# A change to a kernel

A Trainium2 kernel in Tile. Each change is traced through the code before it is run; then its result is given, and at the end why.

## The inputs

From the reference program:

~~~python
kernel_name = 'mk_conv_attn_hybrid_d2_conv_nchw256_a6ef21'
~~~

The reference program's inputs, by name, type and shape:

~~~text
x: float32 [4, 256, 64, 64]
L0_conv_Wq: float32 [256, 256]
L0_conv_bq: float32 [256]
L0_conv_Wk: float32 [256, 256]
L0_conv_bk: float32 [256]
L0_conv_Wv: float32 [256, 256]
L0_conv_bv: float32 [256]
L0_conv_Wo: float32 [256, 256]
L0_conv_bo: float32 [256]
L1_attn_Wp: float32 [128, 256]
L1_attn_bp: float32 [128]
L1_attn_Wg: float32 [1, 128]
L1_ffn_router_w: float32 [8, 256]
L1_ffn_w1: float32 [8, 256, 256]
L1_ffn_b1: float32 [8, 256]
L1_ffn_w2: float32 [8, 256, 256]
L1_ffn_b2: float32 [8, 256]
~~~

## The kernel

This version passes the check below. Parts that the changes do not touch are left out, as marked.

~~~python
from contextlib import ExitStack
import concourse.bass as bass
import concourse.tile as tile
from concourse import mybir
from concourse.masks import make_identity
from concourse._compat import with_exitstack
FP = mybir.dt.float32
AF = mybir.ActivationFunctionType
ALU = mybir.AluOpType
AX = mybir.AxisListType
PSUM = bass.MemoryType.PSUM
P = 128
NEG = -1.0e30
def steps(*gens):
    for g in gens:
        yield from g
@with_exitstack
def hybrid_block_kernel(ctx: ExitStack, tc: tile.TileContext, ins: dict, out: bass.AP):
    nc = tc.nc
    x = ins["x"]
    B, C, HW = x.shape
    W = 64
    NC = C // P
    TB = 512
    NT = TB // P
    NBI = HW // TB
    NB = B * NBI
    E = ins["w1b"].shape[0]
    WIN = 64
    GRP = C // 32
    SCALE = float(C) ** -0.5
    XBUFS = 3
    TBUFS = 4
    XW = TB + 2 * W
    AHEAD = NBI
# ... lines 36 to 48 stand in the diff
    xp = ctx.enter_context(tc.tile_pool(name="xp", bufs=XBUFS))
    xtp = ctx.enter_context(tc.tile_pool(name="xtp", bufs=TBUFS))
    vp = ctx.enter_context(tc.tile_pool(name="vp", bufs=3))
    w1p = ctx.enter_context(tc.tile_pool(name="w1p", bufs=1))
    w2p = ctx.enter_context(tc.tile_pool(name="w2p", bufs=2))
# ... lines 54 to 60 stand in the diff
    ps_s = ctx.enter_context(tc.tile_pool(name="ps_s", bufs=3, space=PSUM))
    xt, xT = {}, {}
    def load_x(g):
        if g >= NB:
            return
        b, i = divmod(g, NBI)
        t = xp.tile([P, NC, XW], FP, tag="x", name=f"x_{g}")
        lo, hi = max(0, i * TB - W), min(HW, i * TB + TB + W)
        at = lo - (i * TB - W)
        nc.sync.dma_start(
            t[:, :, at : at + hi - lo], x[b, :, lo:hi].rearrange("(c p) n -> p c n", p=P)
        )
        xt[g] = t
    def load_xT(g):
        if g >= NB:
            return
        b, i = divmod(g, NBI)
        t = xtp.tile([P, NT, C], FP, tag="xT", name=f"xT_{g}")
        nc.sync.dma_start(
            t, ins["xT"][b, i * TB : (i + 1) * TB, :].rearrange("(t p) c -> p t c", p=P)
        )
        xT[g] = t
    stats = {}
    def channel_stats(g):
        if g >= NB:
            return
        b, i = divmod(g, NBI)
        pool, tag = (xtp, "xT") if g < NBI and g % 3 else (xsp, "xs")
        t = pool.tile([P, NC, TB], FP, tag=tag, name=f"xs_{g}")
        nc.sync.dma_start(
            t, x[b, :, i * TB : (i + 1) * TB].rearrange("(c p) n -> p c n", p=P)
        )
        if i == 0:
            stats[b] = w2p.tile([P, NC, NBI, 6], FP, tag="stats", name=f"stats_{b}")
        for c in range(NC):
            nc.vector.bn_stats(stats[b][:, c, i, :], t[:, c, :])
    for g in range(NBI):
# ... lines 98 to 100 left out
    def load_const(name, shape, src):
        t = const.tile(shape, FP, tag=name, name=name)
        nc.scalar.dma_start(t, src)
        return t
    def proj_w(*names):
        t = w2p.tile([P, len(names), NC, C], FP, tag="back", name=names[0])
        for n, name in enumerate(names):
            nc.scalar.dma_start(t[:, n], ins[name].rearrange("(c p) o -> p c o", p=P))
# ... lines 109 to 111 left out
    bq, bk, bv = (load_const(n, [P, NC], ins[n]) for n in ("bq", "bk", "bv"))
    outb = const.tile([P, C], FP, tag="outb", name="outb")
    nc.scalar.dma_start(outb, ins["bo"].partition_broadcast(P))
    A = ins["WpT"].shape[1]
    wpr = const.tile([P, NC, A + E], FP, tag="wpr", name="wpr")
    nc.scalar.dma_start(wpr[:, :, 0:A], ins["WpT"].rearrange("(c p) a -> p c a", p=P))
    nc.scalar.dma_start(wpr[:, :, A:], ins["rwT"].rearrange("(c p) e -> p c e", p=P))
    bp = load_const("bp", [P, A], ins["bp"].partition_broadcast(P))
    wg = load_const("wg", [P, A], ins["wg"].partition_broadcast(P))
    F1 = NC * C
    w1b = const.tile([P, E, F1 + NC], FP, tag="w1b", name="w1b")
    w2 = const.tile([P, E, NC, C], FP, tag="w2", name="w2")
    b2b = const.tile([P, E, C], FP, tag="b2b", name="b2b")
    def load_experts():
        nc.sync.dma_start(w1b, ins["w1b"].rearrange("e p n -> p e n"))
        for e in range(E):
            nc.sync.dma_start(w2[:, e], ins["w2"][e].rearrange("(c p) f -> p c f", p=P))
        nc.sync.dma_start(b2b, ins["b2"].partition_broadcast(P))
    ident = const.tile([P, P], FP, tag="ident", name="ident")
    make_identity(nc, ident)
    nhalf = const.tile([P, 4], FP, tag="nhalf", name="nhalf")
    nc.gpsimd.memset(nhalf, -0.5)
    gavg = const.tile([P, P], FP, tag="gavg", name="gavg")
    nc.gpsimd.memset(gavg, 1.0 / GRP)
    gview = gavg.rearrange("p (j k) -> p j k", k=GRP)
    nc.gpsimd.affine_select(
        out=gview, in_=gview, compare_op=ALU.is_ge, fill=0.0,
        base=0, pattern=[[-GRP, P // GRP], [0, GRP]], channel_multiplier=1,
    )
    nc.gpsimd.affine_select(
        out=gview, in_=gview, compare_op=ALU.is_ge, fill=0.0,
        base=GRP - 1, pattern=[[GRP, P // GRP], [0, GRP]], channel_multiplier=-1,
    )
    NK = 4 * W
    mask = const.tile([P, NK], FP, tag="mask", name="mask")
    nc.gpsimd.memset(mask, NEG)
    pads = const.tile([P, 3], FP, tag="pads", name="pads")
    nc.gpsimd.memset(pads, NEG)
    for r in range(2):
        part = mask[r * W : (r + 1) * W]
        near = part[:, r * W : (r + 3) * W].rearrange("p (a w) -> p a w", w=W)
        nc.gpsimd.memset(near, 0.0)
        for sign in (1, -1):
            nc.gpsimd.affine_select(
                out=near, in_=near, compare_op=ALU.is_ge, fill=NEG,
                base=1, pattern=[[0, 3], [-sign, W]], channel_multiplier=sign,
            )
        for edge in (0, W - 1):
            nc.gpsimd.affine_select(
                out=pads[r * W : (r + 1) * W], in_=pads[r * W : (r + 1) * W],
                compare_op=ALU.not_equal, fill=0.0,
                base=-edge, pattern=[[0, 3]], channel_multiplier=1,
            )
    logits = []
    for n in range(4):
        t = const.tile([P, NK + 3], FP, tag=f"logits_{n}", name=f"logits_{n}")
        nc.gpsimd.tensor_copy(t[:, NK:], pads)
        logits.append(t)
    band = const.tile([P, P], FP, tag="band", name="band")
    nc.gpsimd.memset(band, 1.0)
    nc.gpsimd.affine_select(
        out=band, in_=band, compare_op=ALU.is_ge, fill=0.0,
        base=0, pattern=[[1, P]], channel_multiplier=-1,
    )
    nc.gpsimd.affine_select(
        out=band, in_=band, compare_op=ALU.is_ge, fill=0.0,
        base=WIN - 1, pattern=[[-1, P]], channel_multiplier=1,
    )
    bandp = const.tile([P, P], FP, tag="bandp", name="bandp")
    nc.gpsimd.memset(bandp, 1.0)
    nc.gpsimd.affine_select(
        out=bandp, in_=bandp, compare_op=ALU.is_ge, fill=0.0,
        base=WIN - 1 - P, pattern=[[-1, P]], channel_multiplier=1,
    )
    before_ = const.tile([P, P], FP, tag="before", name="before")
    nc.gpsimd.memset(before_, 1.0)
    nc.gpsimd.affine_select(
        out=before_, in_=before_, compare_op=ALU.is_gt, fill=0.0,
        base=0, pattern=[[1, P]], channel_multiplier=-1,
# ... lines 191 to 198 stand in the diff
            t, pattern=pattern, base=base, channel_multiplier=by_partition,
            allow_small_or_imprecise_dtypes=True,
        )
# ... lines 202 to 215 stand in the diff
        nc.gpsimd.tensor_tensor(out_, ve[:, :n], nhalf[:, :n], ALU.pow)
    qk = const.tile([P, NC, C], FP, tag="qk", name="qk")
    qb = const.tile([P, NC], FP, tag="qb", name="qb")
    vo = const.tile([P, NC, C + 1], FP, tag="vo", name="vo")
    qbk = const.tile([P, 1], FP, tag="qbk", name="qbk")
    bqb = w2p.tile([P, 2, NC, P], FP, tag="xl_tok", name="bqb")
    for ci in range(NC):
        nc.vector.tensor_copy(bqb[:, 0, ci, :], bq[:, ci : ci + 1].to_broadcast([P, P]))
        nc.vector.tensor_copy(bqb[:, 1, ci, :], bv[:, ci : ci + 1].to_broadcast([P, P]))
    def product(dst, pairs, n, name):
        ps = ps_a.tile([P, n], FP, tag="a", name=f"pw_{name}")
        for k, (lhsT, rhs) in enumerate(pairs):
            nc.tensor.matmul(ps, lhsT, rhs, start=(k == 0), stop=(k == NC - 1))
        return ps
    for c in range(NC):
        cols = slice(c * P, (c + 1) * P)
        both = range(NC)
        ps = product(qk, [(wqT[:, o, cols], wkT[:, o, :]) for o in both], C, f"qk{c}")
        nc.vector.tensor_scalar_mul(qk[:, c, :], ps, SCALE)
        ps = product(qb, [(wkT[:, o, cols], bq[:, o : o + 1]) for o in both], 1, f"qb{c}")
        nc.vector.tensor_scalar_mul(qb[:, c : c + 1], ps, SCALE)
        ps = product(vo, [(wvT[:, o, cols], wo[:, o, :]) for o in both], C, f"vo{c}")
        nc.vector.tensor_copy(vo[:, c, 0:C], ps)
        ps = product(vo, [(wqT[:, o, cols], bk[:, o : o + 1]) for o in both], 1, f"u{c}")
        nc.vector.tensor_scalar_mul(vo[:, c, C : C + 1], ps, SCALE)
    ps = product(qbk, [(bqb[:, 0, o, :], bk[:, o : o + 1]) for o in range(NC)], 1, "qbk")
    nc.vector.tensor_scalar_mul(qbk, ps, SCALE)
    ps = product(outb, [(bqb[:, 1, o, :], wo[:, o, :]) for o in range(NC)], C, "outb")
    nc.vector.tensor_add(outb, outb, ps)
    mean_c = const.tile([P, P], FP, tag="mean_c", name="mean_c")
    nc.gpsimd.memset(mean_c, 1.0 / C)
    ps = product(wpr, [(mean_c, wpr[:, ci, :]) for ci in range(NC)], A + E, "wpr")
# ... lines 248 to 250 left out
    def image_norm(b):
        mv = w2p.tile([P, NC, 2], FP, tag="imv", name=f"imv_{b}")
        for c in range(NC):
            nc.vector.bn_aggr(mv[:, c, :], stats[b][:, c].rearrange("p i s -> p (i s)"))
        mean = w2p.tile([P, NC], FP, tag="imean", name=f"imean_{b}")
        nc.vector.tensor_copy(mean, mv[:, :, 0])
# ... lines 257 to 261 left out
        nc.vector.tensor_add(spread, spread, mv[:, :, 1])
# ... lines 263 to 268 left out
        nc.vector.tensor_mul(vc, vc, mv[:, :, 1])
# ... lines 270 to 274 left out
    def produce(g):
        if g >= NB:
            return
        b, i = divmod(g, NBI)
# ... lines 279 to 281 left out
        t = xn[g] = xt.pop(g)
        lo = W if i == 0 else 0
        hi = XW - W if i == NBI - 1 else XW
        for c in range(NC):
            nc.vector.tensor_scalar(
                t[:, c, lo:hi], t[:, c, lo:hi], mean[:, c : c + 1], rc[:, c : c + 1],
                ALU.subtract, ALU.mult,
# ... lines 289 to 293 left out
        yield
        v = vp.tile([P, NT, C + 1], FP, tag="v", name=f"v_{g}")
        vt[g] = v
        if i == 0:
            v0[b] = w1p.tile([P, C + 1], FP, tag="v0", name=f"v0_{b}")
        for j in range(0 if i == 0 else 1, NT + 1):
            ps = ps_a.tile([P, C + 1], FP, tag="a", name=f"psv_{g}_{j}")
# ... lines 301 to 306 left out
            if j == 2:
                yield
        yield
# ... lines 310 to 312 left out
        H = P // 2
        nc.gpsimd.tensor_scalar(
            qdotb[0:H, 0:1], first[H:P, C : C + 1], qbk[H:P], None, ALU.add
        )
        nc.gpsimd.tensor_scalar(
            qdotb[0:H, 1:NT], v[H:P, 0 : NT - 1, C], qbk[H:P], None, ALU.add
        )
        nc.gpsimd.tensor_scalar(qdotb[H:P, :], v[0:H, :, C], qbk[0:H], None, ALU.add)
        q = w2p.tile([P, NC, TB], FP, tag="q", name=f"q_{g}")
        qt[g] = q
        for co in range(NC):
            ps = ps_a.tile([P, TB], FP, tag="a", name=f"psq_{g}_{co}")
            for ci in range(NC):
                nc.tensor.matmul(
                    ps, qk[:, ci, co * P : (co + 1) * P], t[:, ci, W : W + TB],
                    start=(ci == 0), stop=(ci == NC - 1),
                )
            nc.scalar.activation(q[:, co, :], ps, AF.Identity, bias=qb[:, co : co + 1])
            if co == NC - 1:
                nc.vector.tensor_add(
                    xT[g], xT[g], outb.unsqueeze(1).to_broadcast([P, NT, C])
                )
            yield
    def token_norm(srcs, name):
        mv = w2p.tile([P, NT, 2], FP, tag="tmv", name=f"tmv_{name}")
        for t, src in enumerate(srcs):
            st = w4p.tile([P, 6], FP, tag="tst", name=f"tst_{name}_{t}")
            nc.vector.bn_stats(st, src)
            nc.vector.bn_aggr(mv[:, t, :], st)
        rstd = w2p.tile([P, NT], FP, tag="trstd", name=f"trstd_{name}")
# ... lines 343 to 351 stand in the diff
            tc.add_manual_dep(
                inst.ins, latest[-1].name,
                mybir.DependencyInfo(mybir.DependencyClass.Sync, mybir.DependencyReason.DATA),
                reason="pace of the indirect transfers",
            )
        return inst
    def attend(g):
        if g >= NB:
            return
        b, i = divmod(g, NBI)
        t_, v, q, x1T = xn.pop(g), vt[g], qt.pop(g), xT[g]
        first = v0[b] if i == 0 else vt[g - 1][:, NT - 1, :]
        def softmax(pair):
            top = w4p.tile([P, 2], FP, tag="stop", name=f"stop_{g}_{pair}")
            rows = []
            for u in range(2):
                t = pair + u
                ps = ps_a.tile([P, NK], FP, tag="a", name=f"pss_{g}_{t}")
                for ci in range(NC):
                    nc.tensor.matmul(
                        ps, q[:, ci, t * P : (t + 1) * P], t_[:, ci, t * P : t * P + NK],
                        start=(ci == 0), stop=(ci == NC - 1),
                    )
                s = logits[t]
                nc.vector.tensor_tensor_reduce(
                    out=s[:, 0:NK], in0=ps, in1=mask, scale=1.0, scalar=pads[:, 0:1],
                    op0=ALU.add, op1=ALU.max, accum_out=top[:, u : u + 1],
                )
                rows.append(s)
            qdotb = ct[g][:, pair : pair + 2]
            nc.vector.tensor_add(top, top, qdotb)
            nc.vector.tensor_sub(top, qdotb, top)
            pe = w2p.tile([P, 2, NK + 3], FP, tag="pe", name=f"pe_{g}_{pair}")
            den = w4p.tile([P, 2], FP, tag="den", name=f"den_{g}_{pair}")
            for u in range(2):
                nc.scalar.activation(
                    pe[:, u, :], rows[u], AF.Exp, bias=top[:, u : u + 1],
# ... lines 389 to 392 left out
        def apply(pair, pe, den):
            pt = ps_a.tile([P, 2, 2, P], FP, tag="a", name=f"ptp_{g}_{pair}")
            for u in range(2):
                for j in range(2):
                    nc.tensor.transpose(pt[:, u, j, :], pe[:, u, j * P : (j + 1) * P], ident)
            pT = w2p.tile([P, 2, 2, P], FP, tag="pT", name=f"pT_{g}_{pair}")
            latest.append(nc.scalar.copy(pT, pt).ins)
            yield
            ps = ps_a.tile([P, 2, C], FP, tag="a", name=f"psc_{g}_{pair}")
            for u in range(2):
                t = pair + u
# ... lines 404 to 408 left out
            for u in range(2):
                nc.vector.scalar_tensor_tensor(
                    x1T[:, pair + u, :], ps[:, u, :], den[:, u : u + 1], x1T[:, pair + u, :],
                    ALU.mult, ALU.add,
                )
            yield
        got = [softmax(0)]
        yield
        got.append(softmax(2))
        yield
        yield from apply(0, *got[0])
        yield from apply(2, *got[1])
        load_x(g + XBUFS)
        norm1[g] = token_norm([x1T[:, t, :] for t in range(NT)], f"a{g}")
    def tail(g):
        if not 0 <= g < NB:
            return
        b, i = divmod(g, NBI)
        x1T = xT.pop(g)
        xc = w2p.tile([P, NC, TB], FP, tag="xc", name=f"xc_{g}")
        for c in range(NC):
            pt = ps_a.tile([P, TB], FP, tag="a", name=f"ptx_{g}_{c}")
            for t in range(NT):
                nc.tensor.transpose(
                    pt[:, t * P : (t + 1) * P], x1T[:, t, c * P : (c + 1) * P], ident
                )
            nc.scalar.copy(xc[:, c, :], pt)
        yield
        mv, rstd = norm1.pop(g)
        pj = w2p.tile([P, NT, A], FP, tag="pj", name=f"pj_{g}")
        y8 = w2p.tile([P, NT, E], FP, tag="y8", name=f"y8_{g}")
        for pair in range(0, NT, 2):
            ps = ps_a.tile([P, 2, A + E], FP, tag="a", name=f"psp_{g}_{pair}")
            for u in range(2):
                t = pair + u
                for ci in range(NC):
                    nc.tensor.matmul(
                        ps[:, u, :], xc[:, ci, t * P : (t + 1) * P], wpr[:, ci, :],
                        start=(ci == 0), stop=(ci == NC - 1),
                    )
            for u in range(2):
                t = pair + u
                nc.vector.scalar_tensor_tensor(
                    pj[:, t, :], ps[:, u, 0:A], rstd[:, t : t + 1], bp, ALU.mult, ALU.add
                )
            nc.vector.tensor_copy(y8[:, pair : pair + 2, :], ps[:, :, A:])
            yield
        nc.scalar.activation(pj, pj, AF.Tanh)
        nc.vector.tensor_mul(pj, pj, wg.unsqueeze(1).to_broadcast([P, NT, A]))
        z = w2p.tile([P, NT], FP, tag="z", name=f"z_{g}")
        nc.vector.tensor_reduce(z, pj, AX.X, ALU.add)
        yield
# ... lines 461 to 464 left out
        nc.vector.reciprocal(wx[:, :, C], z)
        gr = w2p.tile([P, NT], FP, tag="gr", name=f"gr_{g}")
        nc.vector.tensor_mul(gr, wx[:, :, C], rstd)
        for t in range(NT):
            nc.vector.tensor_scalar(
                wx[:, t, 0:C], x1T[:, t, :], mv[:, t, 0:1], gr[:, t : t + 1],
                ALU.subtract, ALU.mult,
            )
        nc.vector.tensor_mul(
            wx[:, :, C + 1 :], y8, gr.unsqueeze(2).to_broadcast([P, NT, E])
        )
        yield
        t2 = x1T
        lg = w2p.tile([P, NT, E], FP, tag="lg", name=f"lg_{g}")
        for t in range(NT):
            ps = ps_a.tile([P, C + 1 + E], FP, tag="a", name=f"psw_{g}_{t}")
            before = wx[:, t - 1, :] if t else (wxs[g - 1][:, NT - 1, :] if i else None)
            nc.tensor.matmul(ps, band, wx[:, t, :], start=True, stop=before is None)
            if before is not None:
                nc.tensor.matmul(ps, bandp, before, start=False, stop=True)
            rden = w4p.tile([P, 1], FP, tag="rden", name=f"rden_{g}_{t}")
            nc.vector.reciprocal(rden, ps[:, C : C + 1])
            nc.vector.scalar_tensor_tensor(
                t2[:, t, :], ps[:, 0:C], rden, x1T[:, t, :], ALU.mult, ALU.add
            )
            nc.vector.scalar_tensor_tensor(
                lg[:, t, :], ps[:, C + 1 :], rden, y8[:, t, :], ALU.mult, ALU.add
            )
# ... lines 493 to 502 stand in the diff
        nc.vector.tensor_scalar_add(scale[:, 0, :], rstd, 1.0)
        nc.vector.scalar_tensor_tensor(
            scale[:, 1, :], mv[:, :, 0], -1.0, rstd, ALU.mult, ALU.mult
        )
        for t in range(NT):
            nc.scalar.activation(
# ... lines 509 to 525 stand in the diff
            at = w2p.tile(all_e, FP, tag="at", name=f"at_{g}_{c}")
            nc.vector.tensor_tensor(
                at, lg, best[:, c, :].unsqueeze(2).to_broadcast(all_e), ALU.is_ge
            )
            nc.vector.tensor_mul(at, at, favour)
            first = w2p.tile([P, NT], FP, tag="first", name=f"first_{g}_{c}")
            nc.vector.tensor_reduce(first, at, AX.X, ALU.max)
            nc.vector.tensor_tensor(
                hot[:, c], at, first.unsqueeze(2).to_broadcast(all_e), ALU.is_equal
            )
            if c == 0:
                nc.vector.scalar_tensor_tensor(lg, hot[:, 0], NEG, lg, ALU.mult, ALU.add)
        diff = w2p.tile([P, NT], FP, tag="diff", name=f"diff_{g}")
        nc.vector.tensor_sub(diff, best[:, 0, :], best[:, 1, :])
        nc.vector.tensor_mul(diff, diff, rstd)
        nc.scalar.activation(diff, diff, AF.Tanh, scale=0.5)
        nc.vector.tensor_scalar(comb[:, 0, :], diff, 0.5, 0.5, ALU.mult, ALU.add)
# ... lines 543 to 548 stand in the diff
    def ranks(g):
        if not 0 <= g < NB:
# ... lines 551 to 557 stand in the diff
        psk = ps_a.tile([P, 2, NT, E], FP, tag="a", name=f"psk2_{g}")
        flat = chosen.rearrange("p t e -> p (t e)")
        nc.tensor.matmul(
            psk[:, 0].rearrange("p t e -> p (t e)"), before_, flat, start=True, stop=True
        )
        nc.tensor.matmul(
# ... lines 564 to 570 stand in the diff
        row = w2p.tile([P, NT, E], FP, tag="row", name=f"row_{g}")
# ... lines 572 to 682 stand in the diff
                    nc.tensor.matmul(
# ... lines 684 to 812 stand in the diff
        channel_stats(g + AHEAD)
        gens = [attend(g), ranks(g - 2), tail(g - 1), produce(g + 1)]
        if g == 1:
            load_experts()
        n = 0
        while gens:
            for gen in list(gens):
                if next(gen, gens) is gens:
                    gens.remove(gen)
# ... lines 822 to 831 stand in the diff
    import concourse.bacc as bacc
    from concourse.bass_utils import run_bass_kernel_spmd
    def chunks(v):
        return np.moveaxis(v.reshape(*v.shape[:-1], -1, P), -1, 0)
    x = np.asarray(inputs["x"])
    B, C, H, W = x.shape
    conv, attn, ffn = (
        lambda n, k=k: np.asarray(inputs[k + n]) for k in ("L0_conv_", "L1_attn_", "L1_ffn_")
    )
    laid = {
        "x": x.reshape(B, C, H * W),
        "xT": np.moveaxis(x.reshape(B, C, H * W), 1, 2),
        **{n + "T": conv(n).T for n in ("Wq", "Wk", "Wv")},
        "Wo": conv("Wo"),
        **{n: chunks(conv(n)) for n in ("bq", "bk", "bv")},
        "bo": conv("bo"),
        "WpT": attn("Wp").T,
        "bp": attn("bp"),
        "wg": attn("Wg").reshape(-1),
        "rwT": ffn("router_w").T,
        "w1b": np.concatenate(
            [
                np.moveaxis(ffn("w1").reshape(-1, C // P, P, C), 1, 2).reshape(-1, P, C // P * C),
                np.moveaxis(ffn("b1").reshape(-1, C // P, P), 1, 2),
            ],
            axis=2,
        ),
        "w2": ffn("w2"),
        "b2": ffn("b2"),
    }
    nc = bacc.Bacc("TRN2", target_bir_lowering=False, num_devices=1)
    arrays, aps = {}, {}
    for name, a in laid.items():
# ... lines 865 to 872 stand in the diff
~~~

## The check

Each version is built for the chip and then run in the instruction-level simulator with its race detector on. The run must end, and the outputs must be finite and agree with the reference within bounds. A version can fail by a data race, a semaphore race, a deadlock, NaN or inf, wrong values, a read of memory that it has not written, or a refusal by the build. The simulator fills memory that was never written with NaN and refuses most reads of bytes that still belong to an earlier tile. Tile gives a tile its slot at its first write; tiles of one tag take their slots in the order in which the code first writes them, while other ready work may be reordered; a deadlock over slots is found when the kernel is built.

## Change 1, to the kernel above

~~~diff
--- before.py
+++ after.py
@@ -36,13 +36,16 @@
     FETCH = 3
     I32, U32 = mybir.dt.int32, mybir.dt.uint32
     ENG = mybir.EngineType
-    GROUPS = (4, 8, 8, 6, 4, 2)
-    MOST = max(GROUPS)
+    GROUPS = (2, 3, 4, 4, 4, 4, 4, 4, 2, 1)
     assert sum(GROUPS) == NB
     where = [(k, j) for k, n in enumerate(GROUPS) for j in range(n)]
-    slots_of = [2 * n * TB // P + E - 1 for n in GROUPS]
+    slots_of = [2 * n * TB // P for n in GROUPS]
+    slots_of[-1] += 2 * (E - 1)
+    first_slot = [sum(slots_of[:k]) for k in range(len(GROUPS) + 1)]
     SLOTS = max(slots_of)
-    ROOM = MOST * TB + P
+    N = B * HW
+    ROOM = N + P
+    RW = C + 2 * E
     IN_RANGE = "a slot's expert and row are computed on the chip from counts of a known sum"
     const = ctx.enter_context(tc.tile_pool(name="const", bufs=1))
     xsp = ctx.enter_context(tc.tile_pool(name="xsp", bufs=4))
@@ -54,7 +57,7 @@
     w3p = ctx.enter_context(tc.tile_pool(name="w3p", bufs=3))
     w4p = ctx.enter_context(tc.tile_pool(name="w4p", bufs=4))
     slotp = ctx.enter_context(tc.tile_pool(name="slotp", bufs=3))
-    rowp = ctx.enter_context(tc.tile_pool(name="rowp", bufs=FETCH + 1))
+    rowp = ctx.enter_context(tc.tile_pool(name="rowp", bufs=FETCH + 5))
     w1sp = ctx.enter_context(tc.tile_pool(name="w1sp", bufs=3))
     hbm = ctx.enter_context(tc.tile_pool(name="hbm", bufs=1, space=bass.MemoryType.DRAM))
     ps_a = ctx.enter_context(tc.tile_pool(name="ps_a", bufs=5, space=PSUM))
@@ -191,8 +194,6 @@
     )
     ones = const.tile([P, P], FP, tag="ones", name="ones")
     nc.gpsimd.memset(ones, 1.0)
-    zero = const.tile([P, C], FP, tag="zero", name="zero")
-    nc.gpsimd.memset(zero, 0.0)
     def iota(name, shape, pattern, base=0, by_partition=0):
         t = const.tile(shape, FP, tag=name, name=name)
         nc.gpsimd.iota(
@@ -202,14 +203,27 @@
         return t
     favour = iota("favour", [P, NT, E], [[0, NT], [-1, E]], base=E)
     region = iota("region", [P, E], [[ROOM, E]])
-    steps_of = iota("steps_of", [P, E, MOST * NT], [[0, E], [P, MOST * NT]])
-    upto = const.tile([P, E, E], FP, tag="upto", name="upto")
+    place = iota("place", [P, NT], [[P, NT]], by_partition=1)
+    upto = const.tile([1, E, E], FP, tag="upto", name="upto")
     nc.gpsimd.memset(upto, 1.0)
     nc.gpsimd.affine_select(
         out=upto, in_=upto, compare_op=ALU.is_ge, fill=0.0,
         base=0, pattern=[[1, E], [-1, E]], channel_multiplier=0,
     )
     slot_no = iota("slot_no", [1, SLOTS], [[1, SLOTS]])
+    slot_row = iota("slot_row", [1, SLOTS], [[P, SLOTS]])
+    given = const.tile([1, E], FP, tag="given", name="given")
+    nc.gpsimd.memset(given, 0.0)
+    base = const.tile([1, E + 1], FP, tag="base", name="base")
+    nc.gpsimd.memset(base, float(E * ROOM))
+    blank = const.tile([P, RW], FP, tag="blank", name="blank")
+    nc.gpsimd.memset(blank, 0.0)
+    nc.vector.tensor_scalar_add(
+        blank[:, C + E :].bitcast(U32), place[:, 0:1].to_broadcast([P, E]), float(N)
+    )
+    rows_in = hbm.tile([E * ROOM + P, RW], FP, tag="rows_in", name="rows_in")
+    nc.sync.dma_start(rows_in[E * ROOM :, :], blank)
+    stored = [nc.sync.dma_start(out[N:, :], blank[:, 0:C]).ins]
     def rsqrt(out_, var, eps, n, name):
         ve = w4p.tile([P, 4], FP, tag="ve", name=f"ve_{name}")
         nc.vector.tensor_scalar_add(ve[:, :n], var, eps)
@@ -343,9 +357,8 @@
         rsqrt(rstd, mv[:, :, 1], 1e-5, NT, name)
         return mv, rstd
     wxs, sums, table, norm1 = {}, {}, {}, {}
-    hots, rowfs, combs, shifts, gathered = {}, {}, {}, {}, {}
-    rows_in, rows_out, kept = {}, {}, {}
-    chosens, tokens = {}, {}
+    hots, chosens, tokens = {}, {}, {}
+    dispatched = {k: [] for k in range(len(GROUPS))}
     latest = []
     def paced(inst):
         if latest:
@@ -493,10 +506,10 @@
             if t == 1:
                 yield
         mv, rstd = token_norm([t2[:, t, :] for t in range(NT)], f"f{g}")
-        tok = w2p.tile([P, NT, C], FP, tag="xl_tok", name=f"tok_{g}")
+        tok = w2p.tile([P, NT, RW], FP, tag="xl_tok", name=f"tok_{g}")
         for t in range(NT):
             nc.vector.tensor_scalar(
-                tok[:, t, :], t2[:, t, :], mv[:, t, 0:1], rstd[:, t : t + 1],
+                tok[:, t, 0:C], t2[:, t, :], mv[:, t, 0:1], rstd[:, t : t + 1],
                 ALU.subtract, ALU.mult,
             )
         scale = w2p.tile([P, 2, NT], FP, tag="scale", name=f"scale_{g}")
@@ -509,17 +522,14 @@
                 t2[:, t, :], t2[:, t, :], AF.Identity,
                 scale=scale[:, 0, t : t + 1], bias=scale[:, 1, t : t + 1],
             )
-        kept[g] = hbm.tile([P, NT, C], FP, tag=f"kept_{g}", name=f"kept_{g}")
-        nc.sync.dma_start(kept[g], t2)
+        stored.append(nc.sync.dma_start(
+            out[g * TB : (g + 1) * TB, :].rearrange("(t p) c -> p t c", p=P), t2
+        ).ins)
         load_xT(g + TBUFS)
         yield
         all_e = [P, NT, E]
-        k, j = where[g]
-        if j == 0:
-            hots[k] = w3p.tile([P, MOST, 2, NT, E], FP, tag="hot", name=f"hot_{k}")
-            rowfs[k] = w3p.tile([P, MOST, 2, NT], FP, tag="rowf", name=f"rowf_{k}")
-            combs[k] = w3p.tile([P, MOST, 2, NT], FP, tag="comb", name=f"comb_{k}")
-        hot, rowf, comb = hots[k][:, j], rowfs[k][:, j], combs[k][:, j]
+        hot = hots[g] = w2p.tile([P, 2, NT, E], FP, tag="hot", name=f"hot_{g}")
+        comb = w2p.tile([P, 2, NT], FP, tag="comb", name=f"comb_{g}")
         best = w2p.tile([P, 2, NT], FP, tag="best", name=f"best_{g}")
         for c in range(2):
             nc.vector.tensor_reduce(best[:, c, :], lg, AX.X, ALU.max)
@@ -543,6 +553,15 @@
         nc.vector.tensor_scalar(comb[:, 1, :], diff, -0.5, 0.5, ALU.mult, ALU.add)
         chosen = w2p.tile([P, NT, E], FP, tag="chosen", name=f"chosen_{g}")
         nc.vector.tensor_add(chosen, hot[:, 0], hot[:, 1])
+        weight = w2p.tile([P, 2, NT, E], FP, tag="weight", name=f"weight_{g}")
+        nc.vector.tensor_mul(
+            weight, hot, comb.unsqueeze(3).to_broadcast([P, 2, NT, E])
+        )
+        nc.vector.tensor_add(tok[:, :, C : C + E], weight[:, 0], weight[:, 1])
+        nc.vector.tensor_scalar_add(
+            tok[:, :, C + E :].bitcast(U32), place.unsqueeze(2).to_broadcast([P, NT, E]),
+            float(g * TB),
+        )
         chosens[g] = chosen
         tokens[g] = tok
         yield
@@ -551,7 +570,7 @@
             return
         k, j = where[g]
         n_blocks = GROUPS[k]
-        hot, rowf = hots[k][:, j], rowfs[k][:, j]
+        hot = hots.pop(g)
         chosen, tok = chosens.pop(g), tokens.pop(g)
         yield
         yield
@@ -564,7 +583,7 @@
             psk[:, 1].rearrange("p t e -> p (t e)"), ones, flat, start=True, stop=True
         )
         so_far = w2p.tile([P, NT + 1, E], FP, tag="so_far", name=f"so_far_{g}")
-        nc.vector.tensor_copy(so_far[:, 0, :], region if j == 0 else sums[g - 1][:, NT, :])
+        nc.vector.tensor_copy(so_far[:, 0, :], region if g == 0 else sums[g - 1][:, NT, :])
         for t in range(NT):
             nc.vector.tensor_add(so_far[:, t + 1, :], so_far[:, t, :], psk[:, 1, t, :])
         sums[g] = so_far
@@ -572,111 +591,129 @@
         nc.vector.tensor_add(row, psk[:, 0], so_far[:, 0:NT, :])
         own = w2p.tile([P, 2, NT, E], FP, tag="own", name=f"own_{g}")
         nc.vector.tensor_mul(own, hot, row.unsqueeze(1).to_broadcast([P, 2, NT, E]))
+        rowf = w2p.tile([P, 2, NT], FP, tag="rowf", name=f"rowf_{g}")
         nc.vector.tensor_reduce(rowf, own, AX.X, ALU.add)
         rows = w2p.tile([P, 2, NT], U32, tag="rows", name=f"rows_{g}")
         nc.vector.tensor_copy(rows, rowf)
         yield
-        n_slots = slots_of[k]
-        if j == 0:
-            for kind, held, n in (("in", rows_in, E * ROOM), ("out", rows_out, n_slots * P)):
-                held[k] = hbm.tile(
-                    [n, C], FP, tag=f"rows_{kind}_{k}", name=f"rows_{kind}_{k}"
-                )
-        group = f"dispatch_{k}"
-        def scatter(idx, src):
-            inst = paced(nc.gpsimd.indirect_dma_start(
-                out=rows_in[k], out_offset=bass.IndirectOffsetOnAxis(ap=idx, axis=0),
-                in_=src, in_offset=None,
-            )).ins
-            tc.declare_no_dep(inst, group=group, reason="no two tokens have one row")
-            tc.add_to_no_dep_group(group, inst)
+        def dispatch(inst):
+            for i in range(k + 1):
+                tc.declare_no_dep(
+                    inst, group=f"dispatch_{i}", reason="no two tokens have one row"
+                )
+            tc.declare_no_dep(inst, group="fetch", reason="fetched rows are not written again")
+            tc.add_to_no_dep_group(f"dispatch_{k}", inst)
+            dispatched[k].append(inst)
         for t in range(NT):
             for c in range(2):
-                scatter(rows[:, c, t : t + 1], tok[:, t, :])
+                dispatch(paced(nc.gpsimd.indirect_dma_start(
+                    out=rows_in[:, :],
+                    out_offset=bass.IndirectOffsetOnAxis(ap=rows[:, c, t : t + 1], axis=0),
+                    in_=tok[:, t, :], in_offset=None,
+                )).ins)
             yield
         if j < n_blocks - 1:
             return
-        count = w2p.tile([P, E], FP, tag="count", name=f"count_{k}")
-        nc.vector.tensor_sub(count, so_far[:, NT, :], region)
-        pad = w2p.tile([1, E], I32, tag="pad", name=f"pad_{k}")
-        nc.vector.tensor_copy(pad, so_far[0:1, NT, :])
-        for e in range(E):
-            at = nc.values_load(
-                pad[0:1, e : e + 1], engines=[ENG.SP], min_val=0, max_val=E * ROOM - P,
-                skip_runtime_bounds_check_because=IN_RANGE,
-            )
-            inst = nc.sync.dma_start(rows_in[k][bass.ds(at, P), :], zero).ins
-            tc.declare_no_dep(inst, group=group, reason="no two tokens have one row")
-            tc.add_to_no_dep_group(group, inst)
-        yield
-        tab_e = [P, E, n_blocks * NT]
-        need = w1p.tile([P, E, MOST * NT], FP, tag="need", name=f"need_{k}")[:, :, 0 : n_blocks * NT]
-        nc.vector.tensor_tensor(
-            need, count.unsqueeze(2).to_broadcast(tab_e), steps_of[:, :, 0 : n_blocks * NT], ALU.is_gt
-        )
-        slots = w1p.tile([P, E], FP, tag="slots", name=f"slots_{k}")
-        nc.vector.tensor_reduce(slots, need, AX.X, ALU.add)
-        ends = w1p.tile([P, E, E], FP, tag="ends", name=f"ends_{k}")
-        nc.vector.tensor_mul(ends, upto, slots.unsqueeze(1).to_broadcast([P, E, E]))
-        end = w1p.tile([P, E], FP, tag="end", name=f"end_{k}")
+        n_slots, final = slots_of[k], g == NB - 1
+        if final:
+            pad = w2p.tile([1, E], I32, tag="pad", name=f"pad_{k}")
+            nc.vector.tensor_copy(pad, so_far[0:1, NT, :])
+            for e in range(E):
+                at = nc.values_load(
+                    pad[0:1, e : e + 1], engines=[ENG.SP], min_val=0, max_val=E * ROOM - P,
+                    skip_runtime_bounds_check_because=IN_RANGE,
+                )
+                dispatch(nc.sync.dma_start(rows_in[bass.ds(at, P), :], blank).ins)
+            yield
+        def small(name, shape=(1, E), dtype=FP):
+            return w1p.tile(list(shape), dtype, tag=name, name=f"{name}_{k}")
+        full = small("full", dtype=I32)
+        nc.vector.scalar_tensor_tensor(
+            full, so_far[0:1, NT, :], float(P - 1) if final else 0.0, region[0:1],
+            ALU.add, ALU.subtract,
+        )
+        nc.vector.tensor_single_scalar(full, full, P.bit_length() - 1, op=ALU.arith_shift_right)
+        slots, ends, end, start = small("slots"), small("ends", (1, E, E)), small("end"), small("start")
+        nc.vector.tensor_copy(slots, full)
+        nc.vector.tensor_sub(slots, slots, given)
+        nc.vector.tensor_mul(ends, upto, slots.unsqueeze(1).to_broadcast([1, E, E]))
         nc.vector.tensor_reduce(end, ends, AX.X, ALU.add)
+        nc.vector.tensor_sub(start, end, slots)
+        step = small("step")
+        nc.vector.tensor_sub(base[:, 0:E], given, start)
+        nc.vector.scalar_tensor_tensor(
+            base[:, 0:E], base[:, 0:E], float(P), region[0:1], ALU.mult, ALU.add
+        )
+        nc.vector.tensor_sub(step, base[:, 1:], base[:, 0:E])
+        yield
+        nc.vector.tensor_scalar(start, start, -1.0, float(n_slots), ALU.mult, ALU.add)
+        nc.vector.scalar_tensor_tensor(start, start, 0.0, slots, ALU.max, ALU.min)
+        nc.vector.tensor_add(given, given, start)
         by_e = [1, n_slots, E]
         past = w1p.tile([1, SLOTS, E], FP, tag="past", name=f"past_{k}")[:, 0:n_slots]
         nc.vector.tensor_tensor(
             past, slot_no[:, 0:n_slots].unsqueeze(2).to_broadcast(by_e),
-            end[0:1].unsqueeze(1).to_broadcast(by_e), ALU.is_ge,
-        )
-        which = w1p.tile([1, SLOTS], FP, tag="which", name=f"which_{k}")[:, 0:n_slots]
+            end.unsqueeze(1).to_broadcast(by_e), ALU.is_ge,
+        )
+        which = small("which", (1, SLOTS))[:, 0:n_slots]
         nc.vector.tensor_reduce(which, past, AX.X, ALU.add)
-        nc.vector.tensor_mul(past, past, slots[0:1].unsqueeze(1).to_broadcast(by_e))
-        first_row = w1p.tile([1, SLOTS], FP, tag="first_row", name=f"first_row_{k}")[:, 0:n_slots]
+        tab = table[k] = w3p.tile([1, 2, SLOTS], I32, tag="tab", name=f"tab_{k}")
+        nc.vector.tensor_scalar_min(tab[:, 0, 0:n_slots], which, float(E - 1))
+        yield
+        nc.vector.tensor_mul(past, past, step.unsqueeze(1).to_broadcast(by_e))
+        first_row = small("first_row", (1, SLOTS))[:, 0:n_slots]
         nc.vector.tensor_reduce(first_row, past, AX.X, ALU.add)
-        nc.vector.tensor_sub(first_row, slot_no[:, 0:n_slots], first_row)
-        nc.vector.tensor_scalar_mul(first_row, first_row, float(P))
         nc.vector.scalar_tensor_tensor(
-            first_row, which, float(ROOM), first_row, ALU.mult, ALU.add
-        )
-        nc.vector.scalar_tensor_tensor(
-            first_row, which, float(E), first_row, ALU.is_lt, ALU.mult
-        )
-        nc.vector.tensor_scalar_min(which, which, float(E - 1))
-        tab = w2p.tile([1, 2, SLOTS], I32, tag="tab", name=f"tab_{k}")
-        nc.vector.tensor_copy(tab[:, 0, 0:n_slots], which)
-        nc.vector.tensor_copy(tab[:, 1, 0:n_slots], first_row)
-        table[k] = tab
-        shift = shifts[k] = w3p.tile([P, E], FP, tag="shift", name=f"shift_{k}")
-        nc.vector.tensor_sub(shift, end, slots)
-        nc.vector.scalar_tensor_tensor(shift, shift, float(P), region, ALU.mult, ALU.subtract)
-        yield
-    def experts(k):
-        tab = table[k]
-        def expert_of(n, engines=(ENG.PE, ENG.DVE)):
+            first_row, first_row, base[:, 0:1], slot_row[:, 0:n_slots], ALU.add, ALU.add
+        )
+        nc.vector.tensor_scalar_min(tab[:, 1, 0:n_slots], first_row, float(E * ROOM))
+        ready.append(k)
+        yield
+    ready = []
+    adds = []
+    def experts():
+        total = first_slot[-1]
+        of = [(k, n) for k in range(len(GROUPS)) for n in range(slots_of[k])]
+        def load(m, what, engines, most):
+            k, n = of[m]
             return nc.values_load(
-                tab[0:1, 0, n : n + 1], engines=list(engines), min_val=0,
-                max_val=E - 1, skip_runtime_bounds_check_because=IN_RANGE,
-            )
-        def fetch(n):
-            at = nc.values_load(
-                tab[0:1, 1, n : n + 1], engines=[ENG.SP], min_val=0,
-                max_val=E * ROOM - P, skip_runtime_bounds_check_because=IN_RANGE,
-            )
-            xs = rowp.tile([P, C], FP, tag="xs", name=f"sx_{k}_{n}")
-            nc.sync.dma_start(xs, rows_in[k][bass.ds(at, P), :])
+                table[k][0:1, what, n : n + 1], engines=list(engines), min_val=0,
+                max_val=most, skip_runtime_bounds_check_because=IN_RANGE,
+            )
+        def expert_of(m, engines=(ENG.PE, ENG.DVE)):
+            return load(m, 0, engines, E - 1)
+        def fetch(m):
+            k = of[m][0]
+            assert k in ready
+            at = load(m, 1, [ENG.SP], E * ROOM)
+            xs = rowp.tile([P, RW], FP, tag="xs", name=f"sx_{m}")
+            inst = nc.sync.dma_start(xs, rows_in[bass.ds(at, P), :]).ins
+            for i in range(k + 1, len(GROUPS)):
+                tc.declare_no_dep(
+                    inst, group=f"dispatch_{i}", reason="its rows are of groups up to its own"
+                )
+            tc.add_to_no_dep_group("fetch", inst)
+            for d in dispatched[k]:
+                tc.add_manual_dep(
+                    inst, d.name,
+                    mybir.DependencyInfo(mybir.DependencyClass.Sync, mybir.DependencyReason.DATA),
+                    reason="rows of the slot",
+                )
             return xs
-        def matrix(n):
-            e = expert_of(n, [ENG.Pool])
-            w1s = w1sp.tile([P, F1 + NC], FP, tag="w1s", name=f"w1s_{k}_{n}")
+        def matrix(m):
+            e = expert_of(m, [ENG.Pool])
+            w1s = w1sp.tile([P, F1 + NC], FP, tag="w1s", name=f"w1s_{m}")
             nc.gpsimd.tensor_copy(w1s, w1b[:, e, :])
             return w1s
-        def pixels(n, xs):
-            pt = ps_s.tile([P, NC, P], FP, tag="s", name=f"ptx_{k}_{n}")
+        def pixels(m, xs):
+            pt = ps_s.tile([P, NC, P], FP, tag="s", name=f"ptx_{m}")
             for c in range(NC):
                 nc.tensor.transpose(pt[:, c, :], xs[:, c * P : (c + 1) * P], ident)
-            xc = w2p.tile([P, NC, P], FP, tag="sxc", name=f"xc_{k}_{n}")
+            xc = w2p.tile([P, NC, P], FP, tag="sxc", name=f"xc_{m}")
             nc.scalar.copy(xc, pt)
             return xc
-        def hidden(n, w1s, xc):
-            ps = ps_s.tile([P, NC, P], FP, tag="s", name=f"psh_{k}_{n}")
+        def hidden(m, w1s, xc):
+            ps = ps_s.tile([P, NC, P], FP, tag="s", name=f"psh_{m}")
             for f in range(NC):
                 for ci in range(NC):
                     o = ci * C + f * P
@@ -684,129 +721,74 @@
                         ps[:, f, :], w1s[:, o : o + P], xc[:, ci, :],
                         start=(ci == 0), stop=(ci == NC - 1),
                     )
-            h = w2p.tile([P, NC, P], FP, tag="sh", name=f"h_{k}_{n}")
+            h = w2p.tile([P, NC, P], FP, tag="sh", name=f"h_{m}")
             for f in range(NC):
                 inst = nc.scalar.activation(
                     h[:, f, :], ps[:, f, :], AF.Gelu, bias=w1s[:, F1 + f : F1 + f + 1]
                 )
             latest.append(inst.ins)
             return h
-        def output(n, e, h):
-            ps = ps_s.tile([P, C], FP, tag="s", name=f"psy_{k}_{n}")
+        def output(m, e, h, xs):
+            ps = ps_s.tile([P, C], FP, tag="s", name=f"psy_{m}")
             for f in range(NC):
                 nc.tensor.matmul(
                     ps, h[:, f, :], w2[:, e, f, :], start=(f == 0), stop=(f == NC - 1)
                 )
-            ys = slotp.tile([P, C], FP, tag="ys", name=f"ys_{k}_{n}")
+            ys = slotp.tile([P, C], FP, tag="ys", name=f"ys_{m}")
             nc.vector.tensor_add(ys, ps, b2b[:, e, :])
-            nc.sync.dma_start(rows_out[k][n * P : (n + 1) * P, :], ys)
-        last = slots_of[k]
-        raw = {n: fetch(n) for n in range(FETCH)}
-        xcs, hs = {}, {}
-        for n in range(-2, last):
-            if FETCH <= n + 2 + FETCH < last:
-                raw[n + 2 + FETCH] = fetch(n + 2 + FETCH)
-            if n + 2 < last:
-                xcs[n + 2] = matrix(n + 2), pixels(n + 2, raw.pop(n + 2))
-            if 0 <= n + 1 < last:
-                hs[n + 1] = expert_of(n + 1), hidden(n + 1, *xcs.pop(n + 1))
+            nc.vector.tensor_scalar_mul(ys, ys, xs[:, bass.ds(e + C, 1)])
+            return ys
+        def add(m, ys, xs):
+            k, n = of[m]
+            inst = nc.gpsimd.indirect_dma_start(
+                out=out, out_offset=bass.IndirectOffsetOnAxis(
+                    ap=xs[:, C + E : C + E + 1].bitcast(U32), axis=0
+                ),
+                in_=ys, in_offset=None, compute_op=ALU.add,
+            ).ins
+            behind = adds[-1:]
+            if n == 0:
+                at = 1 + sum(GROUPS[:k])
+                behind = behind + stored[0 if k == 0 else at : at + GROUPS[k]]
+            for d in behind:
+                tc.add_manual_dep(
+                    inst, d.name,
+                    mybir.DependencyInfo(mybir.DependencyClass.Sync, mybir.DependencyReason.DATA),
+                    reason="sums of one row",
+                )
+            adds.append(inst)
+        raw = {m: fetch(m) for m in range(FETCH)}
+        xcs, hs, done = {}, {}, {}
+        for m in range(-2, total + 1):
+            if FETCH <= m + 2 + FETCH < total:
+                raw[m + 2 + FETCH] = fetch(m + 2 + FETCH)
+            if m + 2 < total:
+                xcs[m + 2] = matrix(m + 2), pixels(m + 2, raw[m + 2])
+            if 0 <= m + 1 < total:
+                hs[m + 1] = expert_of(m + 1), hidden(m + 1, *xcs.pop(m + 1))
             yield
-            if n >= 0:
-                output(n, *hs.pop(n))
-                yield
-    def gather(g):
-        k, j = where[g]
-        every = [P, 2 * NT, E]
-        own = w2p.tile(every, FP, tag="own2", name=f"own2_{g}")
-        nc.vector.tensor_mul(
-            own, hots[k][:, j].rearrange("p c t e -> p (c t) e"),
-            shifts[k].unsqueeze(1).to_broadcast(every),
-        )
-        move = w2p.tile([P, 2 * NT], FP, tag="move", name=f"move_{g}")
-        nc.vector.tensor_reduce(move, own, AX.X, ALU.add)
-        rows = w2p.tile([P, 2, NT], U32, tag="backs", name=f"backs_{g}")
-        nc.vector.tensor_add(
-            rows.rearrange("p c t -> p (c t)"), move, rowfs[k][:, j].rearrange("p c t -> p (c t)")
-        )
-        acc = w2p.tile([P, NT, C], FP, tag="back", name=f"back_{g}")
-        nc.sync.dma_start(acc, kept[g])
-        halves = []
-        for pair in range(0, NT, 2):
-            y = xsp.tile([P, 2, 2, C], FP, tag="xs", name=f"yg_{g}_{pair}")
-            for u in range(2):
-                for c in range(2):
-                    t = pair + u
-                    paced(nc.gpsimd.indirect_dma_start(
-                        out=y[:, u, c, :], out_offset=None, in_=rows_out[k],
-                        in_offset=bass.IndirectOffsetOnAxis(ap=rows[:, c, t : t + 1], axis=0),
-                    ))
-                yield
-            halves.append(y)
-        gathered[g] = acc, halves
-    def combine(g):
-        b, i = divmod(g, NBI)
-        k, j = where[g]
-        comb = combs[k][:, j]
-        acc, halves = gathered.pop(g)
-        for t in range(NT):
-            for c in range(2):
-                nc.vector.scalar_tensor_tensor(
-                    acc[:, t, :], halves[t // 2][:, t % 2, c, :], comb[:, c, t : t + 1],
-                    acc[:, t, :], ALU.mult, ALU.add,
-                )
+            if m > 0:
+                add(m - 1, *done.pop(m - 1))
+            if 0 <= m < total:
+                xs = raw.pop(m)
+                done[m] = output(m, *hs.pop(m), xs), xs
             yield
-        nc.sync.dma_start(
-            out[b, i * TB : (i + 1) * TB, :].rearrange("(t p) c -> p t c", p=P), acc
-        )
-    def outputs(k):
-        if k < 0:
-            return
-        at, n = first_of[k], GROUPS[k]
-        for g in range(at, at + n + 1):
-            both = []
-            if g > at:
-                both.append(combine(g - 1))
-            if g < at + n:
-                both.append(gather(g))
-            while both:
-                for gen in list(both):
-                    if next(gen, gens_end) is gens_end:
-                        both.remove(gen)
-                yield
-    gens_end = object()
     first_of = [sum(GROUPS[:k]) for k in range(len(GROUPS))]
-    def group(k):
-        slots, outs = experts(k), outputs(k - 1)
-        n_slots = 2 * slots_of[k]
-        n_outs = (NT + 1) * (GROUPS[k - 1] + 1) if k else 0
-        due = 0.0
-        for _ in slots:
-            yield
-            due += n_outs / n_slots
-            while due >= 1.0:
-                due -= 1.0
-                next(outs, None)
-        for _ in outs:
-            yield
     for g in range(TBUFS):
         load_xT(g)
     for _ in produce(0):
         pass
     STEPS, LAG = 26, 0.35
     begins = [at + 2 + LAG for at in first_of[1:]] + [NB + 2.0]
-    stream, k, done = iter(()), -1, 0
+    knots = [(at, max(0, n - FETCH - 1)) for at, n in zip(begins, first_slot)]
+    stream, done = experts(), 0
     def follow(at):
-        nonlocal stream, k, done
-        while k + 1 < len(GROUPS) and at >= begins[k + 1]:
-            for _ in stream:
-                pass
-            k, done = k + 1, 0
-            stream = group(k)
-        if k < 0:
-            return
-        end = begins[k + 1] if k + 1 < len(GROUPS) else at
-        due = 2 * slots_of[k] * (at - begins[k]) / max(end - begins[k], 1e-9)
-        while done < due:
+        nonlocal done
+        due = 0
+        for (a, m), (b, n) in zip(knots, knots[1:]):
+            if at >= a:
+                due = m + (n - m) * min(1.0, (at - a) / (b - a))
+        while done < 2 * due:
             done += 1
             next(stream, None)
     for g in range(NB + 2):
@@ -822,10 +804,7 @@
                     continue
                 n += 1
                 follow(g + min(n / STEPS, 0.999))
-    follow(NB + 2.0)
     for _ in stream:
-        pass
-    for _ in outputs(len(GROUPS) - 1):
         pass
 def kernel(**inputs):
     import numpy as np
@@ -865,8 +844,8 @@
         a = np.ascontiguousarray(a)
         arrays[f"in_{name}"] = a
         aps[name] = nc.dram_tensor(f"in_{name}", a.shape, FP, kind="ExternalInput").ap()
-    out = nc.dram_tensor("out", (B, H * W, C), FP, kind="ExternalOutput").ap()
+    out = nc.dram_tensor("out", (B * H * W + P, C), FP, kind="ExternalOutput").ap()
     with tile.TileContext(nc) as tc:
         hybrid_block_kernel(tc, aps, out)
     r = run_bass_kernel_spmd(nc, [arrays], core_ids=[0])
-    return np.moveaxis(r.results[0]["out"].reshape(B, H, W, C), -1, 1)
+    return np.moveaxis(r.results[0]["out"][: B * H * W].reshape(B, H, W, C), -1, 1)
~~~

### Trace

1. The hunks, in order.
 - New `GROUPS`, `slots_of`, `first_slot`, `N`, `ROOM`, `RW`; `MOST` goes.
 - `rowp` grows from 4 to 8 buffers.
 - `zero` and `steps_of` go. `place`, `slot_row`, `given`, `base` and `blank` arrive, with one DRAM tile `rows_in`, and `upto` shrinks to one partition.
 - `tok` widens to `RW`, holding weights and token numbers.
 - `t2` is stored straight into `out` (list `stored`); `hot` and `comb` become per-block tiles.
 - `ranks` runs its counts over all blocks and uses new no-dep groups. The slot table is rebuilt on partition 0.
 - `experts` is one stream over all slots, with `add` accumulating into `out`; gather, combine and outputs go.
 - `follow` uses `knots`. `out` gets P spare rows, and the host slices them off.

2. Sizes. The old groups sum to 32, so NB = 32; the new ones are 2+3+6·4+2+1 = 32. With NT = 4, `slots_of` is 16, 24, six of 32, 16, and 8 + 2(E-1). Is the last allowance enough? Each group uses min(available, n_slots). Full slots lag the cumulative allotment by at most E-1, so `given` ≥ 248-(E-1) before the last group. The total need is at most 256+(E-1), which leaves at most 8+2(E-1): exact fit.

3. Slot arithmetic. `base[:, 0:E]` is P·(given-start)+region, and `base[:, E]` stays E·ROOM. `first_row` is base_0 + 128·s + Σ past·step, which telescopes to base_w + 128·s. An expert with zero slots shares its predecessor's end and is passed over. Past all ends the row is E·ROOM + 128·s, clamped by `tensor_scalar_min(..., float(E * ROOM))` to the blank rows. `given` advances by max(0, n_slots-start) capped at `slots`, after `base` and `step` have read the old value. All values are well below 2^24 for a modest E, so fp32 is exact. Truncated experts resume in the next group.

4. Does any fetch touch an unwritten row? For a non-final group the shift by 7 floors the count, so slots hold only complete rows of groups up to k. In the final group P-1 is added, and `dispatch(nc.sync.dma_start(rows_in[bass.ds(at, P), :], blank).ins)` fills past each expert's end. The largest start is (E-1)·ROOM+N = E·ROOM-P, matching `max_val`. The blank rows come from `nc.sync.dma_start(rows_in[E * ROOM :, :], blank)`.

5. Contents of `tok`. Columns 0:C come from the norm, C:C+E from `weight` summed over both choices, and C+E: from `place + g*TB` written as U32. RW = C+2E, so all are covered before the scatter in `ranks`. `place` is 128t+p, which agrees with the "(t p)" store order. `blank` has zero weights and token N+p; `out` has N+P rows. The DMA moves bytes unconverted, so `.bitcast(U32)` on the fetched column recovers the integer. The transposes read only 0:C.

6. Ordering of fetch against dispatch. A fetch exempts only groups `dispatch_{k+1}` onward and adds Sync edges to every member of `dispatched[k]`. Do rows of earlier groups stay ordered? Earlier groups' fetches carry edges to their own dispatches, and all fetches write one `rowp` tag in code order on SP, so those waits precede. The Trainium skill warns that DMAs on one queue are not ordered in completion; here the order comes from waits for completion, not from queue position. Dispatches exempted from "fetch" write rows above any floor already fetched, or pad rows past the final ends: disjoint bytes. The initial blank write meets `out=rows_in[:, :]` of the scatters, with no exemption for it.

7. Accumulation into `out`. The Trainium skill states that an accumulating DMA loses updates when another write to the same bytes lands between its read and write. Each add has an edge to `adds[-1:]`. At n == 0, k = 0 takes `stored[0:3]` (blank plus blocks 0 and 1); k = 1 takes `stored[3:6]`; k = 9 takes `stored[32:33]`. `stored` is one blank followed by blocks in order, so the indices match. Slots of group k hold tokens of groups up to k, and earlier stores are ordered through the chain. Repeated indices within one DMA? A token's two experts differ, one slot serves one expert, and blank or pad rows name distinct N+p. None repeat.

8. Is `assert k in ready` met? `begins[0]` = 4.35, and `ranks(1)` ends in iteration 3. At `begins[k]` the due count is first_slot[k]-4. After d full trips the latest fetch is d+2, and the next half-trip fetches d+3: at d = first_slot-4 that is first_slot-1. So group k is fetched only after `begins[k]`, which follows its ranks. The last knot is (34, first_slot[9]-4); the final drain comes after `ranks(31)` in iteration 33.

9. Slots of tags. In trip j the live `xs` are j-1 through j+5, seven of eight. The fetch of j+5 reuses j-3, whose add was issued in trip j-2. `ys` lives from trip m to m+1 with 3 buffers. `tab` has 3: group 9's is written at g = 33, while group 6's slots are traced by about 31.35 plus a few trips. `hot` and `tok` have two buffers for ranks(g-2) beside tail(g-1). `hot` for block g takes the slot of g-2, whose ranks ended one iteration earlier. No cycle appears.

10. Space per partition: `rowp` goes from 4·1024 to 8·1088 bytes, +4608, and `tok` adds 512. The removed three-buffer `hot` of eight blocks, plus `steps_of`, `need`, `zero`, `own2` and `backs`, offset this. No total is formed here.

11. Operand rules. `full` is I32 when shifted, as bit operations need. The iota step ROOM, 128 above N = 16384 if HW = 4096, is 16512. GpSimd meets no PSUM operand. Accumulating DMAs are issued from GpSimd, as the Trainium skill requires. `xs[:, bass.ds(e + C, 1)]` is a register-held scalar operand on DVE; `e` is loaded for PE and DVE, and C+E-1 is inside RW. Whether the builder takes such a scalar is not shown by these lines, though `b2b[:, e, :]` is already addressed by the same register there. It stays a small residual risk.

12. Removed blocks. The gather waits on `rows_out` and `kept` go with their buffers; the printed lines keep no reference to `zero`, `MOST`, `kept`, `combs` or `shifts`. The final `outputs` drain is replaced by the stream, whose range reaches `total`, so the last `add` (m-1 = total-1) is issued. The weight multiplies before the add, and the stored `t2` is the same base `acc` once started from.

13. Weighing: no fault was reached. The riskiest new access is the read-modify-write of `out` beside the stores of `t2`, closed by `behind = behind + stored[...]` and the chain through `adds[-1:]`. The version is expected to pass.

Verdict before the run: it passes the check (chance of passing: 76 in 100).

### Result

The version passed the check.

## Why change 1 passed

A near version failed with a data race:

~~~text
RaceCondition: Single-core race (core 0)
READ(rows_in_235) without proper synchronization with prior op WRITE(rows_in_235) that updates DMASW0_49 to 32, but this READ only waited on DMASW0_49 >= 16. Both are SDMA packets (numbered per (queue, engine) ring, over the whole run, in the order their producers registered them): prior is packet #8 on SWDGE queue 0 (qPoolDynamic) engine 1; current is packets on HWDGE queue of SP (qSPDynamicHW) engines 0,1,2,3,4,5,6,7,8,9,10,11,12,13,14,15 (#51 on engine 0): different DMA queues, and nothing but a waited semaphore orders packets across queues. Remedy: wait the earlier DMA's semaphore before i [cut]
[cut]
~~~

From that version to this one:

~~~diff
--- before.py
+++ after.py
@@ -598,7 +598,10 @@
         yield
         def dispatch(inst):
-            tc.declare_no_dep(inst, group="dispatch", reason="no two tokens have one row")
+            for i in range(k + 1):
+                tc.declare_no_dep(
+                    inst, group=f"dispatch_{i}", reason="no two tokens have one row"
+                )
             tc.declare_no_dep(inst, group="fetch", reason="fetched rows are not written again")
-            tc.add_to_no_dep_group("dispatch", inst)
+            tc.add_to_no_dep_group(f"dispatch_{k}", inst)
             dispatched[k].append(inst)
         for t in range(NT):
@@ -686,13 +689,15 @@
             xs = rowp.tile([P, RW], FP, tag="xs", name=f"sx_{m}")
             inst = nc.sync.dma_start(xs, rows_in[bass.ds(at, P), :]).ins
-            tc.declare_no_dep(inst, group="dispatch", reason="its own group's are named below")
+            for i in range(k + 1, len(GROUPS)):
+                tc.declare_no_dep(
+                    inst, group=f"dispatch_{i}", reason="its rows are of groups up to its own"
+                )
             tc.add_to_no_dep_group("fetch", inst)
-            if m == first_slot[k] or True:
-                for d in dispatched[k]:
-                    tc.add_manual_dep(
-                        inst, d.name,
-                        mybir.DependencyInfo(mybir.DependencyClass.Sync, mybir.DependencyReason.DATA),
-                        reason="rows of the slot",
-                    )
+            for d in dispatched[k]:
+                tc.add_manual_dep(
+                    inst, d.name,
+                    mybir.DependencyInfo(mybir.DependencyClass.Sync, mybir.DependencyReason.DATA),
+                    reason="rows of the slot",
+                )
             return xs
         def matrix(m):
~~~

The easiest place to break is the read in `fetch`: it takes rows that indirect Pool transfers scatter into `rows_in` at addresses known only at run time. What holds it is `for i in range(k + 1, len(GROUPS))` in front of `declare_no_dep`. A slot's rows come from groups up to its own, so only later groups are exempt. Tile's own tracking stays in force between the fetch and every member of `dispatch_0` to `dispatch_{k}`, beside the manual edges.

The near version put all scatters in one group, "dispatch", and exempted every fetch from it, leaving order to the loop over `dispatched[k]`. Its message shows a READ of `rows_in` on the SP queue that waited for `DMASW0_49 >= 16`, where the prior Pool write raises it to 32.

The rule comes from the message and from the Trainium skill: different DMA queues are not ordered, and only a waited completion semaphore orders them. The message does not name the group; the second count on the semaphore makes an early scatter likely. Why the manual edges fell short is not shown; that the blanket exemption also weakened them is likely, not run.

On a chip. No chip run of this version is shown, and a pass in the simulator leaves that open.

The trace in hindsight. The forecast was right. Step 6 decided it: "all fetches write one `rowp` tag in code order on SP, so those waits precede" relies on the manual edges. The near version makes the same `add_manual_dep` calls and has the same tag, but under its blanket exemption it raced; the narrower exemption, which step 6 does quote, leaves tracked dependencies on groups up to k.

Recounted and sound: 32 blocks, the last allotment 8 + 2(E-1), the `stored` slices, the knots, seven live `xs`.

Step 10's 1088 bytes and +512 imply E = 8, which the printed input shapes give. The pass settles its space doubt and step 11's register-addressed scalar for the build and simulator.

To carry over. When a change exempts DMA reads from tracked dependencies and names the needed writes by hand, check that the exemption leaves out every group whose rows the read can touch; do not count on manual edges alone to restore the wait.
